# A change to a kernel

A Trainium2 kernel in raw Bass. Each change is traced through the code before it is run; then its result is given, and at the end why.

## The inputs

The reference program's inputs, by name, type and shape:

~~~text
L0_attn_input_states: float32 [2, 512, 512]
L0_attn_in_proj_w: float32 [18560, 512]
L0_attn_conv_w: float32 [10240, 1, 4]
L0_attn_conv_b: float32 [10240]
L0_attn_dt_bias: float32 [128]
L0_attn_A_log: float32 [128]
L0_attn_D: float32 [128]
L0_attn_norm_w: float32 [8192]
L0_attn_out_w: float32 [512, 8192]
L0_ffn_w1: float32 [1376, 512]
L0_ffn_w3: float32 [1376, 512]
L0_ffn_w2: float32 [512, 1376]
L0_ffn_lora_A1: float32 [16, 512]
L0_ffn_lora_B1: float32 [1376, 16]
L0_ffn_lora_A3: float32 [16, 512]
L0_ffn_lora_B3: float32 [1376, 16]
L0_ffn_lora_A2: float32 [16, 1376]
L0_ffn_lora_B2: float32 [512, 16]
~~~

## The kernel

This version passes the check below. Parts that the changes do not touch are left out, as marked.

~~~python
from contextlib import ExitStack
import concourse.bass as bass
from concourse import mybir
F32 = mybir.dt.float32
F32R = mybir.dt.float32r
ALU = mybir.AluOpType
ACT = mybir.ActivationFunctionType
P = 128
BATCH, SEQ, HID = 2, 512, 512
TOK = BATCH * SEQ
KT = HID // P
HEADS, HDIM, GROUPS = 128, 64, 8
GH = HEADS // GROUPS
GCH = GH * HDIM
CT = GCH // P
INTER = HEADS * HDIM
CHUNKS = TOK // P
SEQ_CHUNKS = SEQ // P
TILES = CT + 2
HALVES = TILES * BATCH
TAPS = 4
CONV = INTER + 2 * GROUPS * P
FFN = 1376
FT = -(-FFN // P)
FLAST = FFN - (FT - 1) * P
RANK = 16
LORA_SCALE = 32.0 / 16.0
EPS = 1e-5
QUARTERS = 4
QH = GH // QUARTERS
RING = 2
PIECE = KT * P
GATE_PIECES = KT * GCH // PIECE
WPIECES = GATE_PIECES + CT
QV = 2
FRAW = 4
FSPLIT = 8
FHID = 4
FLATE = 3
CB_AT, COPY_AT, SCORES_AT = 8, 11, 13
SILU_LAG = 3
EARLY = 2
LN_AT, ECUM_AT, TURN_COLS_AT, COLS_AT, FIRST_GAPS_AT = 1, (5, 7), (8, 10, 12, 14), (9, 11, 13, 15), 16
DT_AT, GAPS_TILE, SCORES_TILE = (1, 2), 7, 8
W_AT = [1 + w for w in range(GATE_PIECES)] + [1 + GATE_PIECES + w * 3 // 2 for w in range(CT)]
STACK = 3 * 2 * RANK
LA_COLS = KT * STACK + 2
NPAR = TILES * TAPS + TILES + CT
CONV_B0 = TILES * TAPS
NORM0 = CONV_B0 + TILES
CUM, DT, ELAST, ECUM = range(4)
def head_u(b):
    return 3 * b + 2
def head_dt(b):
    return 3 * BATCH + (4 + 2 * SEQ_CHUNKS) * b + 3
def head_cum(b):
    return head_dt(b) + 1 + SEQ_CHUNKS
def head_last(b):
    return head_cum(b) + SEQ_CHUNKS
def act_e(b):
    return BATCH + b + 1
def act_sig(b):
    return 2 * BATCH + 1 + b + 1
def act_ln(b):
    return 3 * BATCH + 1 + b + 1
def act_elast(b):
    return 4 * BATCH + 1 + 2 * (b + 1)
ACT_CDEC = act_elast(BATCH - 1) + 1
UP_ORDER = [(0, 0), (1, 0), (0, 1), (1, 1)] + [(m, b) for m in range(2, FT) for b in range(BATCH)]
def up_done(m):
    return UP_ORDER.index((m, BATCH - 1)) + 1
def rows_of(m):
    return P if m < FT - 1 else FLAST
def build(nc, x_in, wx_in, w_in, wdt_in, par_in, dt_bias_in, a_log_in, d_in,
          w1_in, w3_in, w2_in, la_in, lb_in, l2_in, out):
    rows_dram = nc.dram_tensor("cum_scratch", (CHUNKS, HEADS, P), F32, kind="Internal").ap()
    cols_dram = nc.dram_tensor("cols_scratch", (GROUPS, P, 4 * CHUNKS * GH), F32, kind="Internal").ap()
    cdec_dram = nc.dram_tensor("cdec_scratch", (HEADS, CHUNKS), F32, kind="Internal").ap()
    with ExitStack() as ctx:
        def sb(name, shape, dt=F32):
            return ctx.enter_context(nc.sbuf_tensor(name, shape, dt))
        def sem(name):
            return ctx.enter_context(nc.semaphore(name))
# ... lines 84 to 95 left out
        one = sb("one", [P, 1])
# ... lines 97 to 122 left out
        def tok(c):
            return slice(c * P, (c + 1) * P)
        def seq(b):
            return slice(b * SEQ, (b + 1) * SEQ)
# ... lines 127 to 130 left out
        WIDLE = len(w_raw)
        w_raw = w_raw + [raw_w[:, n, :] for n in range(WPIECES - WIDLE)]
        def xn(k, c):
            if k == 0:
                return skip[:, 0, (c % 2) * HID:(c % 2 + 1) * HID].rearrange("p (k t) -> p k t", k=KT)
            return x_ch[:, 0:KT, tok(c)]
# ... lines 137 to 155 left out
        a2 = [(skip[0:RANK, 1, :], y[0:RANK, :])[m // CT][:, (m % CT) * P:(m % CT) * P + rows_of(m)] for m in range(FT)]
        b2T = state[0:RANK, 512:1024]
        bank = [ctx.enter_context(nc.psum_tensor(f"bank{i}", [P, 512], F32)) for i in range(8)]
        proj, xt, yb, cbb, ob = bank[0:2], bank[2:4], bank[4:6], bank[6], bank[7]
# ... lines 160 to 162 left out
        def norm_bank(k, c):
            return (xt + yb)[c % 4] if k == 0 else cbb if c < CHUNKS - 1 else yb[1]
# ... lines 165 to 174 left out
        cum0_loaded = sem("cum0_loaded")
        f_loaded = [sem(f"f_loaded{i}") for i in range(FRAW)]
        w2_loaded = [sem(f"w2_loaded{i}") for i in range(FT)]
        lora_loaded = sem("lora_loaded")
        lora2_loaded = sem("lora2_loaded")
        out_stored = sem("out_stored")
        const_ready = sem("const_ready")
# ... lines 182 to 184 left out
        var_ready = sem("var_ready")
        inv_ready = sem("inv_ready")
        xn_ready = sem("xn_ready")
        xnT_psum = sem("xnT_psum")
# ... lines 189 to 239 left out
        lb_h_ready = sem("lb_h_ready")
        lb_l_ready = sem("lb_l_ready")
        low_psum = sem("low_psum")
        low_h_ready = sem("low_h_ready")
        low_l_ready = sem("low_l_ready")
        b2_scaled = sem("b2_scaled")
        lora_psum = sem("lora_psum")
        merged = sem("merged")
        fw_h_ready = sem("fw_h_ready")
        fw_l_ready = sem("fw_l_ready")
        w2_h_ready = sem("w2_h_ready")
        w2_l_ready = sem("w2_l_ready")
# ... lines 252 to 260 left out
        def n_state(c):
            return sum(1 for q in range(c) if q % SEQ_CHUNKS < SEQ_CHUNKS - 1)
        def n_inter(c):
            return sum(1 for q in range(c) if q % SEQ_CHUNKS > 0)
        def n_fade(c):
            return sum(1 for q in range(c) if 0 < q % SEQ_CHUNKS < SEQ_CHUNKS - 1)
        NSTATE, NINTER, NFADE = n_state(CHUNKS), n_inter(CHUNKS), n_fade(CHUNKS)
        def half(h):
            return slice(h * 512, (h + 1) * 512)
        def per_head(ap):
            return ap.rearrange("p (h d) -> p h d", h=ap.shape[1] // HDIM)
        def spread(ap, n):
            return ap.unsqueeze(2).broadcast_to([ap.shape[0], ap.shape[1], n])
        def cum_col(c, h):
            return cum0[:, h:h + 1] if c % CHUNKS == 0 else cols[:, CUM, c, h:h + 1]
        def w_part(w, gate_tile, out_tile):
            if w < GATE_PIECES:
                return gate_tile[:, w // 2, half(w % 2)]
            return out_tile[:, w - GATE_PIECES, :]
        def wx_slot(t):
            return (1 + t) % RING
        @block.sync
        def _(sp):
            def load_wx(g, t):
                sp.dma_start(raw_x[:, wx_slot(t), :], wx_in[g, t]).then_inc(wx_loaded[wx_slot(t)], 16)
            def load_w(g, w):
                sp.dma_start(w_raw[w], w_in[g, w]).then_inc(w_loaded[w], 16)
            def load_par(g):
                sp.dma_start(par[:, :], par_in[g]).then_inc(par_loaded, 16)
            def load_cols(g):
                sp.dma_start(cols[:, :, :, :].rearrange("p k c h -> p (k c h)"), cols_dram[g]).then_inc(cols_loaded, 16)
                rows = cdec_dram.rearrange("(g h) c -> g (h c)", g=GROUPS)[g]
                sp.dma_start(cdec[:, :, :].rearrange("p h c -> p (h c)"),
                             rows.unsqueeze(0).broadcast_to([P, GH * CHUNKS])).then_inc(cols_loaded, 16)
                sp.dma_start(d_row[:, :], d_in[g].unsqueeze(0).broadcast_to([P, GH])).then_inc(cols_loaded, 16)
            def load_cum0(g):
                sp.dma_start(cum0[:, :], cols_dram[g, :, 0:GH]).then_inc(cum0_loaded, 16)
            def store_rows(b):
                cs = slice(b * SEQ_CHUNKS, (b + 1) * SEQ_CHUNKS)
                sp.dma_start(rows_dram[cs].rearrange("c h t -> h c t"),
                             ncumT[:, seq(b)].rearrange("p (c t) -> p c t", c=SEQ_CHUNKS)).then_inc(rows_stored, 16)
            def load_decay(g, c, q):
                rows = rows_dram[c].rearrange("(n h) t -> n (h t)", h=QH)[g * QUARTERS + q]
                sp.dma_start(decay[:, q * QH:(q + 1) * QH, :].rearrange("p h t -> p (h t)"),
                             rows.unsqueeze(0).broadcast_to([P, QH * P])).then_inc(decay_loaded[q], 16)
# ... lines 306 to 323 left out
            def stream(g, t):
                if t + RING < TILES:
                    sp.wait_ge(wx_l_ready, g * TILES + t + 2)
                    load_wx(g, t + RING)
                if WIDLE + t < WPIECES:
                    sp.wait_ge(w_l_ready, g * WPIECES + t + 1)
                    load_w(g, WIDLE + t)
            def load_f(p):
                n = KT * rows_of(p // 2)
                src = (w1_in, w3_in)[p % 2][:, (p // 2) * PIECE:(p // 2) * PIECE + n]
                sp.dma_start(raw[:, p % FRAW, 0:n], src).then_inc(f_loaded[p % FRAW], 16)
            def scan(g, following):
                if following is not None:
                    sp.wait_ge(wx_l_ready, g * TILES + TILES + 1)
                    for t in range(RING):
                        load_wx(following, t)
                    sp.wait_ge(w_l_ready, g * WPIECES + WPIECES)
                    for w in range(RING):
                        load_w(following, w)
                    sp.wait_ge(x_ready, g * HALVES + HALVES)
                    load_cum0(following)
                    load_par(following)
                else:
                    sp.wait_ge(wx_l_ready, GROUPS * TILES + 1)
                    sp.wait_ge(w_l_ready, GROUPS * WPIECES)
                    for p in range(FRAW):
                        load_f(p)
                for c in range(CHUNKS):
                    for q in range(QUARTERS):
                        sp.wait_ge(y_psum, (g * CHUNKS + c) * QUARTERS + q + 1)
                        if c + 1 < CHUNKS:
                            load_decay(g, c + 1, q)
                        elif following is not None:
                            load_decay(following, 0, q)
                if following is not None:
                    for w in range(RING, RING + 2):
                        load_w(following, w)
                    sp.wait_ge(g_ready, g * CHUNKS + CHUNKS)
                    for w in range(RING + 2, RING + 8):
                        load_w(following, w)
                    load_cols(following)
                    sp.wait_ge(sq_ready, g * CHUNKS + CHUNKS)
                    for w in range(RING + 8, RING + 10):
                        load_w(following, w)
                    sp.wait_ge(gT_psum, g * (2 * CHUNKS) + 2 * CHUNKS)
                    for w in range(RING + 10, WIDLE):
                        load_w(following, w)
# ... lines 371 to 403 left out
            sp.wait_ge(gT_psum, GROUPS * CHUNKS * 2)
            sp.dma_start(b2T, l2_in[:, 0:HID]).then_inc(lora2_loaded, 16)
            sp.dma_start(skip[0:RANK, 1, :], l2_in[:, HID:HID + GCH]).then_inc(lora2_loaded, 16)
            sp.dma_start(y[0:RANK, 0:FFN - GCH], l2_in[:, HID + GCH:HID + FFN]).then_inc(lora2_loaded, 16)
            for m in range(FT):
                sp.dma_start(w2_raw[m][0:rows_of(m), :], w2_in[0:rows_of(m), m, :]).then_inc(w2_loaded[m], 16)
            for p in range(FRAW, 2 * FT):
                sp.wait_ge(fw_l_ready, p - FRAW + 1)
                load_f(p)
            out_t = out.rearrange("(c p) n -> c p n", p=P)
# ... lines 414 to 417 left out
        @block.gpsimd
        def _(pool):
            pool.memset(ident[:, :], 0.0).then_inc(pool_step, 1)
            pool.memset(causal[:, :], 1.0).then_inc(pool_step, 1)
            pool.memset(one[:, :], 1.0).then_inc(pool_step, 1)
            pool.memset(minus_half[:, :], -0.5).then_inc(pool_step, 1)
            pool.memset(eps[:, :], EPS).then_inc(pool_step, 1)
            pool.wait_ge(pool_step, 5)
            pool.affine_select(out=ident[:, :], in_=ident[:, :], compare_op=ALU.not_equal, fill=1.0, base=0,
                               pattern=[[-1, P]], channel_multiplier=1).then_inc(const_ready, 1)
            pool.affine_select(out=causal[:, :], in_=causal[:, :], compare_op=ALU.is_ge, fill=0.0, base=0,
                               pattern=[[1, P]], channel_multiplier=-1).then_inc(const_ready, 1)
            def norm_inverse(k, c):
                n = k * CHUNKS + c
                pool.wait_ge(moments_ready, n + 1)
                pool.tensor_tensor(inv_std[:, c:c + 1], moments[:, c, 1:2], eps[:, :], ALU.add).then_inc(var_ready, 1)
                pool.wait_ge(var_ready, n + 1)
                pool.tensor_tensor(inv_std[:, c:c + 1], inv_std[:, c:c + 1], minus_half[:, :], ALU.pow).then_inc(inv_ready, 1)
            def wx_low(g, t):
                pool.wait_ge(wx_h_ready, g * TILES + t + 2)
                s = wx_slot(t)
                pool.tensor_tensor(wx_l[:, s, :], raw_x[:, s, :], wx_h[:, s, :].bitcast(F32),
                                   ALU.subtract).then_inc(wx_l_ready, 1)
            def w_low(g, w):
                pool.wait_ge(w_h_ready, g * WPIECES + w + 1)
                if w >= GATE_PIECES:
                    n = NORM0 + w - GATE_PIECES
                    pool.tensor_tensor(w_raw[w], w_raw[w], par[:, n:n + 1].broadcast_to([P, PIECE]),
                                       ALU.mult).then_inc(ow_scaled, 1)
                    pool.wait_ge(ow_scaled, g * CT + w - GATE_PIECES + 1)
                dst, src = w_part(w, wg_l, ow_l), w_part(w, wg_h, ow_h)
                pool.tensor_tensor(dst, w_raw[w], src.bitcast(F32), ALU.subtract).then_inc(w_l_ready, 1)
            def skip_of(g, c):
                pool.wait_ge(x_copied, g * CHUNKS + c + 1)
                s = per_head(skip[:, c % 2, :])
                pool.tensor_tensor(s, s, spread(d_row[:, :], HDIM), ALU.mult).then_inc(skip_ready, 1)
            for c in range(CHUNKS):
                norm_inverse(0, c)
                if c == 5:
                    wx_low(0, -1)
            wx_low(0, 0)
            wx_low(0, 1)
            def weights(g):
                pool.wait_ge(par_loaded, g * 16 + 16)
                for n in range(HALVES):
                    if n % BATCH == 1 and n // BATCH + RING < TILES:
                        wx_low(g, n // BATCH + RING)
                    if n in W_AT:
                        w_low(g, W_AT.index(n))
            def fw_low(p):
                n = KT * rows_of(p // 2)
                pool.wait_ge(fw_h_ready, p + 1)
                pool.tensor_tensor(fw_l[:, p % FSPLIT, 0:n], raw[:, p % FRAW, 0:n], fw_h[:, p % FSPLIT, 0:n].bitcast(F32),
                                   ALU.subtract).then_inc(fw_l_ready, 1)
            def scan(g, last):
                pool.wait_ge(cols_loaded, g * 48 + 48)
                skip_of(g, 0)
                for c in range(CHUNKS):
                    if c + 1 < CHUNKS:
                        skip_of(g, c + 1)
                    pool.wait_ge(sq_ready, g * CHUNKS + c + 1)
                    if c >= 2:
                        pool.wait_ge(acc_ready, g * CHUNKS + c - 1)
                    pool.tensor_tensor(mean_sq[:, c % 2:c % 2 + 1], ssq[:, c % 2:c % 2 + 1], eps[:, :],
                                       ALU.add).then_inc(mean_ready, 1)
                    pool.wait_ge(mean_ready, g * CHUNKS + c + 1)
                    pool.tensor_tensor(rstd[:, c % 2:c % 2 + 1], mean_sq[:, c % 2:c % 2 + 1], minus_half[:, :],
                                       ALU.pow).then_inc(rstd_ready, 1)
                    if last and c > 0:
                        norm_inverse(1, c - 1)
                    if last and c == CHUNKS - 2:
                        fw_low(0)
                        fw_low(1)
                    if not last and c >= CHUNKS - RING:
                        wx_low(g, TILES + c - CHUNKS + RING)
            weights(0)
            with pool.Fori(0, GROUPS - 1) as g:
                scan(g, False)
                weights(g + 1)
            scan(GROUPS - 1, True)
            norm_inverse(1, CHUNKS - 1)
            pool.wait_ge(la_h_ready, 1)
            pool.tensor_tensor(la_l, la_raw, la_h.bitcast(F32), ALU.subtract).then_inc(la_l_ready, 1)
            fw_low(2)
            fw_low(3)
            pool.wait_ge(fw_l_ready, FRAW)
            pool.wait_ge(lb_h_ready, FT)
            for m in range(FT):
                mid = slice(2 * RANK, 4 * RANK)
                pool.tensor_tensor(lb[m][mid, :], lb_raw[mid, m * P:m * P + rows_of(m)], lb[m][mid, :].bitcast(F32),
                                   ALU.subtract).then_inc(lb_l_ready, 1)
            pool.wait_ge(lb_l_ready, FT)
            for p in range(FRAW, 2 * FT):
                fw_low(p)
            for m in range(FT):
                r, s = rows_of(m), (2 * FT + m) % FSPLIT
                pool.wait_ge(w2_h_ready, m + 1)
                pool.tensor_tensor(fw_l[0:r, s, :], w2_raw[m][0:r, :], fw_h[0:r, s, :].bitcast(F32),
                                   ALU.subtract).then_inc(w2_l_ready, 1)
        @block.scalar
        def _(act):
            def norm_high(k, c):
                act.wait_ge(xnT_psum, k * CHUNKS + c + 1)
                act.activation(x_h[:, :, tok(c)], norm_bank(k, c)[:, :].rearrange("p (k t) -> p k t", k=KT),
                               ACT.Copy).then_inc(x_h_ready, 1)
            def wx_high(g, t):
                s = wx_slot(t)
                if t < 0:
                    act.wait_ge(wx_loaded[s], 16)
                elif s == wx_slot(-1):
                    act.wait_ge(wx_loaded[s], g * (16 * TILES // RING) + 16 * ((t + 1) // RING) + 16)
                else:
                    act.wait_ge(wx_loaded[s], g * (16 * TILES // RING) + 16 * (t // RING) + 16)
                if t >= RING:
                    act.wait_ge(proj_ready, g * HALVES + BATCH * (t - RING + 1))
                act.activation(wx_h[:, s, :], raw_x[:, s, :], ACT.Copy).then_inc(wx_h_ready, 1)
            def w_high(g, w):
                act.wait_ge(w_loaded[w], g * 16 + 16)
                if w < GATE_PIECES:
                    last = act.activation(w_part(w, wg_h, ow_h), w_raw[w], ACT.Copy)
                else:
                    n = NORM0 + w - GATE_PIECES
                    last = act.activation(w_part(w, wg_h, ow_h), w_raw[w], ACT.Copy, scale=par[:, n:n + 1])
                last.then_inc(w_h_ready, 1)
            for c in range(CHUNKS):
                norm_high(0, c)
                if c == 1:
                    wx_high(0, -1)
            wx_high(0, 0)
            act.wait_ge(small_loaded, 32)
            for b in range(BATCH):
                act.wait_ge(dt_psum, b + 1)
                act.activation(absz[:, seq(b)], dt_bank[b][:, :], ACT.Abs, bias=dt_bias[:, :]).then_inc(act_head, 1)
            for b in range(BATCH):
                act.wait_ge(act_head, b + 1)
                act.activation(expz[:, seq(b)], absz[:, seq(b)], ACT.Exp, scale=-1.0).then_inc(act_head, 1)
            act.activation(a_pos[:, :], a_log[:, :], ACT.Exp).then_inc(act_head, 1)
            wx_high(0, 1)
            for b in range(BATCH):
                act.activation(sigz[:, seq(b)], absz[:, seq(b)], ACT.Sigmoid).then_inc(act_head, 1)
            def head(n):
                if n == LN_AT:
                    act.wait_ge(act_head, act_sig(BATCH - 1))
                    for b in range(BATCH):
                        act.wait_ge(dve_head, head_u(b))
                        act.activation(lnp[:, seq(b)], onep[:, seq(b)], ACT.Ln).then_inc(act_head, 1)
                if n in ECUM_AT:
                    b = ECUM_AT.index(n)
                    act.wait_ge(dve_head, head_last(b))
                    act.activation(ecumT[:, seq(b)], ncumT[:, seq(b)], ACT.Exp, scale=-1.0).then_inc(act_head, 1)
                    act.activation(elastT[:, seq(b)], fix[:, seq(b)], ACT.Exp).then_inc(act_head, 1)
                    if b == BATCH - 1:
                        act.activation(cdecT[:, :], ncumT.rearrange("p (c t) -> p c t", c=CHUNKS)[:, :, P - 1], ACT.Exp,
                                       scale=-1.0).then_inc(act_head, 1)
                if n in COLS_AT:
                    k = COLS_AT.index(n)
                    if k == 0:
                        act.wait_ge(w_l_ready, RING + 4)
                    for b in range(BATCH):
                        m = k * BATCH + b
                        act.wait_ge(cols_psum, m + 1)
                        if m >= 4:
                            act.wait_ge(cols_stored[m % 4], 16)
                        src = xt[b][:, :].rearrange("p (c g h) -> p g c h", c=SEQ_CHUNKS, g=GROUPS)
                        dst = colsT[m % 4].rearrange("p (g c h) -> p g c h", g=GROUPS, c=SEQ_CHUNKS)
                        if m == 0:
                            act.activation(cum0[:, :], src[:, 0, 0, :], ACT.Copy, scale=-1.0)
                        act.activation(dst, src, ACT.Copy, scale=-1.0 if k == CUM else 1.0).then_inc(cols_out, 1)
                if n == FIRST_GAPS_AT:
                    gaps_of(0, 0)
                    exp_of(0, 0)
            def tap_of(g, n):
                t = n // BATCH
                if n >= 4:
                    act.wait_ge(x_ready, g * HALVES + n - 3)
                act.wait_ge(proj_ready, g * HALVES + n + 1)
                act.activation(conv[:, n % 4, :], conv_bank[n % 4][:, :], ACT.Identity,
                               bias=par[:, CONV_B0 + t:CONV_B0 + t + 1],
                               scale=par[:, t * TAPS + TAPS - 1:t * TAPS + TAPS]).then_inc(tap_ready, 1)
            def silu_of(g, n):
                t, b = n // BATCH, n % BATCH
                act.wait_ge(conv_ready, g * HALVES + n + 1)
                dst = bcT[:, t, :] if t < 2 else x_ch[:, t - 2, :]
                act.activation(dst[:, seq(b)], conv[:, n % 4, :], ACT.Silu).then_inc(x_ready, 1)
            def copy_x(g, c):
                if c >= 2:
                    act.wait_ge(y_sum, g * CHUNKS + c - 1)
                act.wait_ge(xdt_ready, g * CHUNKS + c + 1)
                for h in range(2):
                    last = act.activation(skip[:, c % 2, half(h)], xt[h][:, :], ACT.Copy)
                last.then_inc(x_copied, 1)
            def copy_b(g, c):
                act.wait_ge(cb_psum, g * CHUNKS + c + 1)
                act.wait_ge(cb_ready, g * CHUNKS + c + 1)
                act.activation(b_tok[:, c % 2, :], cbb[:, P:2 * P], ACT.Copy).then_inc(b_tok_ready, 1)
            def gaps_of(g, c):
                if c == CHUNKS:
                    act.wait_ge(cum0_loaded, g * 16 + 16)
                for q in range(QUARTERS):
                    act.wait_ge(decay_loaded[q], g * (16 * CHUNKS) + 16 * c + 16)
                    for h in range(q * QH + QV, (q + 1) * QH):
                        last = act.activation(decay[:, h, :], decay[:, h, :], ACT.Relu, bias=cum_col(c, h))
                    last.then_inc(gap_act, 1)
            def exp_of(g, c):
                for q in range(QUARTERS):
                    act.wait_ge(gap_act, (g * CHUNKS + c) * QUARTERS + q + 1)
                    act.wait_ge(gap_dve, (g * CHUNKS + c) * QUARTERS + q + 1)
                    d = decay[:, q * QH:(q + 1) * QH, :]
                    act.activation(d, d, ACT.Exp, scale=-1.0).then_inc(exp_ready, 1)
            def gate_of(g, c):
                if c > 0:
                    act.wait_ge(g_ready, g * CHUNKS + c)
                    act.wait_ge(sq_ready, g * CHUNKS + c)
                act.wait_ge(gate_psum, g * CHUNKS + c + 1)
                for h in range(2):
                    last = act.activation(sg[:, half(h)], proj[h][:, :], ACT.Silu)
                last.then_inc(sg_ready, 1)
            def gT_high(g, c):
                for h in range(2):
                    act.wait_ge(gT_psum, (g * CHUNKS + c) * 2 + h + 1)
                    act.activation(gT_h[:, h * 4:h * 4 + 4, :], yb[h][:, :].rearrange("p (k t) -> p k t", k=4),
                                   ACT.Copy).then_inc(gT_h_ready, 1)
            def fw_high(p):
                n = KT * rows_of(p // 2)
                act.wait_ge(f_loaded[p % FRAW], 16 * (p // FRAW) + 16)
                if p == 0:
                    act.wait_ge(gate_psum, GROUPS * CHUNKS)
                if p == FSPLIT - 1:
                    act.wait_ge(low_psum, 2 * BATCH - 2)
                if p >= FSPLIT:
                    act.wait_ge(h_psum, up_done((p - FSPLIT) // 2))
                act.activation(fw_h[:, p % FSPLIT, 0:n], raw[:, p % FRAW, 0:n], ACT.Copy).then_inc(fw_h_ready, 1)
            def convolve(g, beside=None):
                act.wait_ge(par_loaded, g * 16 + 16)
                for n in range(HALVES + SILU_LAG):
                    if n < HALVES:
                        tap_of(g, n)
                    if n >= SILU_LAG:
                        silu_of(g, n - SILU_LAG)
                    if n < HALVES and n % BATCH == 1 and n // BATCH + RING < TILES:
                        wx_high(g, n // BATCH + RING)
                    if n in W_AT:
                        w_high(g, W_AT.index(n))
                    if n == COPY_AT:
                        copy_b(g, 0)
                    if n == HALVES - 1:
                        act.wait_ge(cols_loaded, g * 48 + 48)
                    if beside:
                        beside(n)
                act.wait_ge(w_l_ready, g * WPIECES + WPIECES)
                gate_of(g, 0)
                copy_x(g, 0)
            def scan(g, last):
                for c in range(CHUNKS):
                    if c + 1 < CHUNKS:
                        copy_x(g, c + 1)
                        copy_b(g, c + 1)
                    act.wait_ge(g_ready, g * CHUNKS + c + 1)
                    if c >= 2:
                        act.wait_ge(mean_ready, g * CHUNKS + c - 1)
                    act.activation(sg[:, :], y[:, :], ACT.Square, scale=GCH ** -0.5,
                                   accum_out=ssq[:, c % 2:c % 2 + 1]).then_inc(sq_ready, 1)
                    gT_high(g, c)
                    if last and c > 1:
                        norm_high(1, c - 2)
                    if not last and c >= CHUNKS - RING:
                        wx_high(g, TILES + c - CHUNKS + RING)
                    if c + 1 < CHUNKS or not last:
                        gaps_of(g, c + 1)
                        exp_of(g, c + 1)
                    if c + 1 < CHUNKS:
                        gate_of(g, c + 1)
                    if last and c == CHUNKS - 2:
                        fw_high(0)
                        fw_high(1)
            convolve(0, head)
            with act.Fori(0, GROUPS - 1) as g:
                scan(g, False)
                convolve(g + 1)
            scan(GROUPS - 1, True)
            act.wait_ge(lora_loaded, 32)
            act.activation(la_h, la_raw, ACT.Copy).then_inc(la_h_ready, 1)
            act.activation(lb_raw, lb_raw, ACT.Copy, scale=LORA_SCALE).then_inc(lb_scaled, 1)
            def hid_high(m):
                r = rows_of(m)
                act.wait_ge(hidden_ready, up_done(m))
                if m >= FHID:
                    act.wait_ge(f_step, m - FHID + 1)
                act.activation(hid_h[0:r, m % FHID, :], hidden[m][0:r, :], ACT.Copy).then_inc(hid_h_ready, 1)
            def w2_high(m):
                r, p = rows_of(m), 2 * FT + m
                if m < FSPLIT:
                    act.wait_ge(h_psum, up_done((p - FSPLIT) // 2))
                else:
                    act.wait_ge(f_step, m - FSPLIT + 1)
                act.wait_ge(merged, m + 1)
                act.activation(fw_h[0:r, p % FSPLIT, :], w2_raw[m][0:r, :], ACT.Copy).then_inc(w2_h_ready, 1)
            fw_high(2)
            fw_high(3)
            norm_high(1, CHUNKS - 2)
            act.wait_ge(o_psum, GROUPS * CHUNKS)
            act.wait_ge(lb_scaled, 1)
            for m in range(FT):
                act.activation(lb[m], lb_raw[:, m * P:m * P + rows_of(m)], ACT.Copy).then_inc(lb_h_ready, 1)
            def low_high(b):
                act.wait_ge(low_psum, b + 1)
                for k in range(2):
                    act.activation(low[k][:, seq(b)], low_bank[b][0:STACK, :], ACT.Copy,
                                   scale=masks[0:STACK, k:k + 1]).then_inc(low_h_ready, 1)
            low_high(0)
            norm_high(1, CHUNKS - 1)
            act.wait_ge(lora2_loaded, 48)
            act.activation(b2T, b2T, ACT.Copy, scale=LORA_SCALE).then_inc(b2_scaled, 1)
            for n, (t, b) in enumerate(UP_ORDER):
                m, r = n // BATCH, rows_of(t)
                if n == 1:
                    low_high(1)
                act.wait_ge(h_psum, n + 1)
                if n >= 2:
                    act.wait_ge(hidden_ready, n - 1)
                act.activation(silu1[0:r, n % 2, :], proj[n % 2][0:r, :], ACT.Silu).then_inc(h_silu, 1)
                if n % BATCH == 0:
                    continue
                if m + 2 < FT:
                    fw_high(2 * m + 4)
                    fw_high(2 * m + 5)
                if 0 < m <= FHID:
                    hid_high(m - 1)
                if m >= FT - 2:
                    w2_high(m - FT + 2)
            for m in range(FT):
                if m >= 2:
                    w2_high(m)
                if m >= FHID:
                    hid_high(m)
        @block.vector
        def _(dve):
            def norm_moments(k, c):
                n = k * CHUNKS + c
                if k == 0:
                    dve.wait_ge(x_loaded[c], 16)
                else:
                    dve.wait_ge(acc_ready, (GROUPS - 1) * CHUNKS + c + 1)
                dve.bn_stats(stats[:, c, :], acc[:, c, :]).then_inc(stats_ready, 1)
                dve.wait_ge(stats_ready, n + 1)
                dve.bn_aggr(moments[:, c, :], stats[:, c, :]).then_inc(moments_ready, 1)
            def norm_apply(k, c):
                n = k * CHUNKS + c
                dve.wait_ge(inv_ready, n + 1)
                if k == 0 and c >= 2:
                    dve.wait_ge(xnT_psum, c - 1)
                dve.tensor_scalar(xn(k, c), acc[:, c, :].rearrange("p (k t) -> p k t", k=KT), moments[:, c, 0:1],
                                  inv_std[:, c:c + 1], ALU.subtract, ALU.mult).then_inc(xn_ready, 1)
            def norm_low(k, c):
                dve.wait_ge(x_h_ready, k * CHUNKS + c + 1)
                dve.tensor_tensor(x_l[:, :, tok(c)], norm_bank(k, c)[:, :].rearrange("p (k t) -> p k t", k=KT),
                                  x_h[:, :, tok(c)].bitcast(F32), ALU.subtract).then_inc(x_l_ready, 1)
            for i in range(CHUNKS + 3):
                if i < CHUNKS:
                    norm_moments(0, i)
                if i >= 3:
                    norm_low(0, i - 3)
                if 1 <= i <= CHUNKS:
                    norm_apply(0, i - 1)
            done = [0]
            def step(ins):
                done[0] += 1
                ins.then_inc(dve_head, 1)
                return done[0]
            def after(n):
                dve.wait_ge(dve_head, n)
            for b in range(BATCH):
                v = seq(b)
                dve.wait_ge(act_head, act_e(b))
                step(dve.tensor_scalar(dtT[:, v], dt_bank[b][:, :], dt_bias[:, :], 0.0, ALU.add, ALU.max))
                n = step(dve.tensor_scalar(onep[:, v], expz[:, v], 1.0, None, ALU.add))
                assert n == head_u(b)
                after(n)
                step(dve.scalar_tensor_tensor(out=fix[:, v], in0=onep[:, v], scalar=-1.0, in1=expz[:, v],
                                              op0=ALU.add, op1=ALU.subtract))
            def head(t):
                if t in DT_AT:
                    b = DT_AT.index(t)
                    v = seq(b)
                    dve.wait_ge(const_ready, 2)
                    dve.wait_ge(act_head, act_ln(b))
                    after(3 * (b + 1))
                    after(step(dve.tensor_tensor(fix[:, v], fix[:, v], sigz[:, v], ALU.mult)))
                    after(step(dve.tensor_tensor(fix[:, v], lnp[:, v], fix[:, v], ALU.subtract)))
                    n = step(dve.tensor_tensor(dtT[:, v], dtT[:, v], fix[:, v], ALU.add))
                    assert n == head_dt(b)
                    after(n)
                    after(step(dve.tensor_scalar(dA[:, v], dtT[:, v], a_pos[:, :], None, ALU.mult)))
# ... lines 811 to 819 left out
                if t == GAPS_TILE:
                    dve.wait_ge(cols_out, 1)
                    prepare_gaps(0, 0)
            def prepare_x(g, c):
                dve.wait_ge(xt_ready, g * CHUNKS + c + 1)
                for h in range(2):
                    last = dve.tensor_tensor(per_head(xdt[:, c % 2, half(h)]), per_head(xt[h][:, :]),
                                             spread(cols[:, DT, c, h * 8:h * 8 + 8], HDIM), ALU.mult)
                last.then_inc(xdt_ready, 1)
            def prepare_xw(g, c):
                if c % SEQ_CHUNKS == SEQ_CHUNKS - 1:
                    return
                dve.wait_ge(xdt_ready, g * CHUNKS + c + 1)
                if n_state(c) > 0:
                    dve.wait_ge(st_psum, g * NSTATE + n_state(c))
                last = dve.tensor_tensor(per_head(xw[:, :]), per_head(xdt[:, c % 2, :]),
                                         spread(cols[:, ELAST, c, :], HDIM), ALU.mult)
                last.then_inc(xw_ready, 1)
            def prepare_cb(g, c):
                dve.wait_ge(cb_psum, g * CHUNKS + c + 1)
                dve.tensor_tensor(cb[:, c % 2, :], cbb[:, 0:P], causal[:, :], ALU.mult).then_inc(cb_ready, 1)
            def prepare_gaps(g, c):
                if c == CHUNKS:
                    dve.wait_ge(cum0_loaded, g * 16 + 16)
                for q in range(QUARTERS):
                    dve.wait_ge(decay_loaded[q], g * (16 * CHUNKS) + 16 * c + 16)
                    for h in range(q * QH, q * QH + QV):
                        last = dve.tensor_scalar(decay[:, h, :], decay[:, h, :], cum_col(c, h), 0.0,
                                                 ALU.add, ALU.max)
                    last.then_inc(gap_dve, 1)
            def prepare_scores(g, c):
                dve.wait_ge(cb_ready, g * CHUNKS + c + 1)
                for q in range(QUARTERS):
                    dve.wait_ge(exp_ready, (g * CHUNKS + c) * QUARTERS + q + 1)
                    d = decay[:, q * QH:(q + 1) * QH, :]
                    dve.tensor_tensor(d, d, cb[:, c % 2, :].unsqueeze(1).broadcast_to([P, QH, P]),
                                      ALU.mult).then_inc(score_ready, 1)
            def scale_across(g, c):
                if c % SEQ_CHUNKS == 0:
                    return
                dve.wait_ge(z_psum, g * NINTER + n_inter(c) + 1)
                for h in range(2):
                    last = dve.tensor_tensor(per_head(proj[h][:, :]), per_head(proj[h][:, :]),
                                             spread(cols[:, ECUM, c, h * 8:h * 8 + 8], HDIM), ALU.mult)
                last.then_inc(z_ready, 1)
            def combine(g, c):
                dve.wait_ge(skip_ready, g * CHUNKS + c + 1)
                if c > 0:
                    dve.wait_ge(sq_ready, g * CHUNKS + c)
                    dve.wait_ge(gT_psum, (g * CHUNKS + c) * 2)
                for h in range(2):
                    dve.wait_ge(y_psum, (g * CHUNKS + c) * QUARTERS + (h + 1) * (QUARTERS // 2))
                    last = dve.tensor_tensor(y[:, half(h)], yb[h][:, :], skip[:, c % 2, half(h)], ALU.add)
                last.then_inc(y_sum, 1)
                scale_across(g, c)
                fade_state(g, c)
                dve.wait_ge(y_sum, g * CHUNKS + c + 1)
                if c % SEQ_CHUNKS > 0:
                    dve.wait_ge(z_ready, g * NINTER + n_inter(c) + 1)
                    for h in range(2):
                        last = dve.tensor_tensor(y[:, half(h)], y[:, half(h)], proj[h][:, :], ALU.add)
                    last.then_inc(y_total, 1)
                    dve.wait_ge(y_total, g * NINTER + n_inter(c) + 1)
                dve.wait_ge(sg_ready, g * CHUNKS + c + 1)
                dve.tensor_tensor(y[:, :], y[:, :], sg[:, :], ALU.mult).then_inc(g_ready, 1)
            def fade_state(g, c):
                if not 0 < c % SEQ_CHUNKS < SEQ_CHUNKS - 1:
                    return
                dve.wait_ge(z_psum, g * NINTER + n_inter(c) + 1)
                dve.wait_ge(state_ready, g * NSTATE + n_state(c))
                dve.tensor_tensor(per_head(state[:, :]), per_head(state[:, :]), spread(cdec[:, :, c], HDIM),
                                  ALU.mult).then_inc(state_decayed, 1)
            def advance_state(g, c):
                if c % SEQ_CHUNKS == SEQ_CHUNKS - 1:
                    return
                fade = c % SEQ_CHUNKS > 0
                dve.wait_ge(st_psum, g * NSTATE + n_state(c) + 1)
                if fade:
                    dve.wait_ge(state_decayed, g * NFADE + n_fade(c) + 1)
                for h in range(2):
                    if fade:
                        last = dve.tensor_tensor(state[:, half(h)], state[:, half(h)], xt[h][:, :], ALU.add)
                    else:
                        last = dve.tensor_copy(state[:, half(h)], xt[h][:, :])
                last.then_inc(state_ready, 1)
            def accumulate(g, c):
                dve.wait_ge(o_psum, g * CHUNKS + c + 1)
                dve.wait_ge(rstd_ready, g * CHUNKS + c + 1)
                dve.scalar_tensor_tensor(out=acc[:, c, :], in0=ob[:, :], scalar=rstd[:, c % 2:c % 2 + 1], in1=acc[:, c, :],
                                         op0=ALU.mult, op1=ALU.add).then_inc(acc_ready, 1)
            def gT_low(g, c):
                for h in range(2):
                    dve.wait_ge(gT_h_ready, (g * CHUNKS + c) * 2 + h + 1)
                    ks = slice(h * 4, h * 4 + 4)
                    dve.tensor_tensor(gT_l[:, ks, :], yb[h][:, :].rearrange("p (k t) -> p k t", k=4),
                                      gT_h[:, ks, :].bitcast(F32), ALU.subtract).then_inc(gT_l_ready, 1)
            def convolve(g, scores_tile, beside=None):
                for t in range(TILES):
                    order = [(s, b) for s in range(1, TAPS) for b in range(BATCH)]
                    if t == TILES - 1:
                        order = [(s, b) for b in range(BATCH) for s in range(1, TAPS)]
                    for s, b in order:
                        n = t * BATCH + b
                        w = par[:, t * TAPS + TAPS - 1 - s:t * TAPS + TAPS - s]
                        if s == 1:
                            dve.wait_ge(tap_ready, g * HALVES + n + 1)
                        else:
                            before = sum(1 for q in order[:order.index((s - 1, b)) + 1] if q[0] < TAPS - 1)
                            dve.wait_ge(tap_step, (g * TILES + t) * (BATCH * (TAPS - 2)) + before)
                        dve.scalar_tensor_tensor(out=conv[:, n % 4, s:], in0=conv_bank[n % 4][:, 0:SEQ - s], scalar=w,
                                                 in1=conv[:, n % 4, s:], op0=ALU.mult, op1=ALU.add
                                                 ).then_inc(conv_ready if s == TAPS - 1 else tap_step, 1)
                    if t == CB_AT // BATCH:
                        prepare_cb(g, 0)
                    if beside:
                        beside(t)
                    if t == scores_tile:
                        prepare_scores(g, 0)
                dve.wait_ge(w_l_ready, g * WPIECES + WPIECES)
                dve.wait_ge(cols_loaded, g * 48 + 48)
                prepare_x(g, 0)
                prepare_xw(g, 0)
            def scan(g, last):
                for c in range(CHUNKS):
                    if c + 1 < CHUNKS:
                        prepare_x(g, c + 1)
                        prepare_cb(g, c + 1)
                    combine(g, c)
                    advance_state(g, c)
                    gT_low(g, c)
                    if last and c > 1:
                        norm_low(1, c - 2)
                    if c + 1 < CHUNKS or not last:
                        prepare_gaps(g, c + 1)
                    if c + 1 < CHUNKS:
                        prepare_xw(g, c + 1)
                    if c > 0:
                        accumulate(g, c - 1)
                        if last:
                            norm_moments(1, c - 1)
                    if c + 1 < CHUNKS:
                        prepare_scores(g, c + 1)
                    if last and c > 0:
                        norm_apply(1, c - 1)
                accumulate(g, CHUNKS - 1)
            convolve(0, SCORES_TILE, head)
            with dve.Fori(0, GROUPS - 1) as g:
                scan(g, False)
                convolve(g + 1, SCORES_AT // BATCH)
            scan(GROUPS - 1, True)
            def low_low(b):
                bot = slice(4 * RANK, STACK)
                dve.wait_ge(low_h_ready, b * 2 + 2)
                for k in range(2):
                    dve.scalar_tensor_tensor(out=low[k][bot, seq(b)], in0=low_bank[b][bot, :], scalar=masks[bot, k:k + 1],
                                             in1=low[k][bot, seq(b)].bitcast(F32), op0=ALU.mult,
                                             op1=ALU.subtract).then_inc(low_l_ready, 1)
            norm_moments(1, CHUNKS - 1)
            norm_low(1, CHUNKS - 2)
            norm_apply(1, CHUNKS - 1)
            low_low(0)
            norm_low(1, CHUNKS - 1)
            def merge(m):
                r = rows_of(m)
                dve.wait_ge(lora_psum, m + 1)
                dve.wait_ge(w2_loaded[m], 16)
                w = w2_raw[m][0:r, :]
                dve.tensor_tensor(w, w, (cbb, ob)[m % 2][0:r, :], ALU.add).then_inc(merged, 1)
            def hid_low(m):
                r = rows_of(m)
                dve.wait_ge(hid_h_ready, m + 1)
                dve.tensor_tensor(hid_l[0:r, m % FHID, :], hidden[m][0:r, :], hid_h[0:r, m % FHID, :].bitcast(F32),
                                  ALU.subtract).then_inc(hid_l_ready, 1)
            for n, (t, b) in enumerate(UP_ORDER):
                m, r = n // BATCH, rows_of(t)
                if n == 1:
                    low_low(1)
                dve.wait_ge(h_silu, n + 1)
                dve.tensor_tensor(hidden[t][0:r, seq(b)], xt[n % 2][0:r, :], silu1[0:r, n % 2, :],
                                  ALU.mult).then_inc(hidden_ready, 1)
                if n % BATCH == 0:
                    continue
                merge(m)
                if 0 < m <= FHID:
                    hid_low(m - 1)
            for m in range(FHID, FT):
                hid_low(m)
            for c in range(CHUNKS):
                dve.wait_ge(f_psum, c + 1)
                dve.tensor_tensor(acc[:, c, :], bank[c][:, :], acc[:, c, :], ALU.add).then_inc(result_ready, 1)
        @block.tensor
        def _(pe):
            def split_product(dst, terms, more=False):
                for k, (wh, wl, xh, xl) in enumerate(terms):
                    pe.matmul(dst, wh, xh, start=(k == 0), stop=False)
                    pe.matmul(dst, wh, xl, start=False, stop=False)
                    last = pe.matmul(dst, wl, xh, start=False, stop=(k == len(terms) - 1 and not more))
                return last
            def norm_transpose(k, c):
                pe.wait_ge(xn_ready, k * CHUNKS + c + 1)
                if k == 0 and c >= 4:
                    pe.wait_ge(x_l_ready, c - 3)
                for q in range(KT):
                    last = pe.transpose(norm_bank(k, c)[:, tok(q)], xn(k, c)[:, q, :], ident[:, :])
                last.then_inc(xnT_psum, 1)
            def wx_product(dst, t, b):
                s = wx_slot(t)
                return split_product(dst, [(wx_h[:, s, tok(q)], wx_l[:, s, tok(q)], x_h[:, q, seq(b)], x_l[:, q, seq(b)])
                                           for q in range(KT)])
            pe.wait_ge(const_ready, 2)
            for c in range(CHUNKS - 1):
                norm_transpose(0, c)
            pe.wait_ge(wx_l_ready, 1)
            for b in range(BATCH):
# ... lines 1034 to 1037 left out
            def turn_cols(n):
                if n not in TURN_COLS_AT:
                    return
                k = TURN_COLS_AT.index(n)
# ... lines 1042 to 1073 left out
            def match(g, c):
                if c == 0:
                    pe.wait_ge(x_ready, g * HALVES + 2 * BATCH)
                else:
                    pe.wait_ge(b_tok_ready, g * CHUNKS + c)
                pe.matmul(cbb[:, 0:P], bcT[:, 0, tok(c)], bcT[:, 1, tok(c)], start=True, stop=True)
                pe.transpose(cbb[:, P:2 * P], bcT[:, 0, tok(c)], ident[:, :]).then_inc(cb_psum, 1)
# ... lines 1081 to 1110 left out
            def turn_g(g, c):
                pe.wait_ge(g_ready, g * CHUNKS + c + 1)
                for h in range(2):
                    for k in range(4):
                        last = pe.transpose(yb[h][:, tok(k)], y[:, tok(h * 4 + k)], ident[:, :])
                    last.then_inc(gT_psum, 1)
# ... lines 1117 to 1124 left out
            def project_in(g, n):
                t, b = n // BATCH, n % BATCH
                if b == 0:
                    pe.wait_ge(wx_l_ready, g * TILES + t + 2)
                if n >= 4:
                    pe.wait_ge(conv_ready, g * HALVES + n - 3)
                wx_product(conv_bank[n % 4][:, :], t, b).then_inc(proj_ready, 1)
            def convolve(g, first, beside=None):
                for n in range(first, HALVES):
                    project_in(g, n)
                    if n == CB_AT:
                        match(g, 0)
                    if beside:
                        beside(n)
                gate(g, 0, (0,))
                turn_x(g, 0)
                gate(g, 0, (1,))
            def scan(g, last):
                for c in range(CHUNKS):
                    if c == 0:
                        inside(g, c)
                    if c + 1 < CHUNKS:
                        turn_x(g, c + 1)
                        if last and c > 2:
                            pe.wait_ge(x_l_ready, CHUNKS + c - 2)
                        match(g, c + 1)
                    if c > 0:
                        inside(g, c)
                        across(g, c)
                    if c == 0:
                        gate(g, 1, (0,))
                    new_state(g, c)
                    if c > 0:
                        project_out(g, c - 1)
                    if last and c > 1:
                        pe.wait_ge(b_tok_ready, g * CHUNKS + min(c + 2, CHUNKS))
                        norm_transpose(1, c - 2)
                    turn_g(g, c)
                    if c + 1 < CHUNKS:
                        gate(g, c + 1, (0, 1) if c > 0 else (1,))
# ... lines 1165 to 1172 left out
            def low_product(b):
                pe.wait_ge(x_l_ready, CHUNKS + SEQ_CHUNKS * (b + 1))
                split_product(low_bank[b][0:STACK, :], [
                    (la_h[:, q * STACK:(q + 1) * STACK], la_l[:, q * STACK:(q + 1) * STACK], x_h[:, q, seq(b)], x_l[:, q, seq(b)])
                    for q in range(KT)]).then_inc(low_psum, 1)
            def second_lora(m):
                if m >= 2:
                    pe.wait_ge(merged, m - 1)
                pe.matmul((cbb, ob)[m % 2][0:rows_of(m), :], a2[m], b2T, start=True, stop=True).then_inc(lora_psum, 1)
            def up(n):
                t, b = UP_ORDER[n]
                r = rows_of(t)
                pe.wait_ge(fw_l_ready, 2 * t + 2)
                if n >= 2:
                    pe.wait_ge(hidden_ready, n - 1)
# ... lines 1188 to 1191 left out
            def up_lora(n):
                t, b = UP_ORDER[n]
                for k, dst in enumerate((proj[n % 2], xt[n % 2])):
                    last = pe.matmul(dst[0:rows_of(t), :], lb[t], low[k][:, seq(b)], start=False, stop=True)
                last.then_inc(h_psum, 1)
# ... lines 1197 to 1207 left out
            norm_transpose(1, CHUNKS - 1)
            pe.wait_ge(b2_scaled, 1)
            pe.wait_ge(acc_ready, GROUPS * CHUNKS)
            pe.wait_ge(x_l_ready, 2 * CHUNKS - 1)
# ... lines 1212 to 1221 left out
            def second(m, c):
                r, s = rows_of(m), (2 * FT + m) % FSPLIT
                a, b = hid_h[0:r, m % FHID, tok(c)], hid_l[0:r, m % FHID, tok(c)]
                pe.matmul(bank[c][:, :], a, fw_h[0:r, s, :], start=(m == 0), stop=False)
                pe.matmul(bank[c][:, :], a, fw_l[0:r, s, :], start=False, stop=False)
                return pe.matmul(bank[c][:, :], b, fw_h[0:r, s, :], start=False, stop=(m == FT - 1))
# ... lines 1228 to 1243 left out
def kernel(**inputs):
# ... lines 1245 to 1250 left out
    def grouped(rows):
        tail = rows.shape[1:]
        x = rows[:INTER].reshape(GROUPS, CT, P, *tail)
        b = rows[INTER:INTER + GROUPS * P].reshape(GROUPS, 1, P, *tail)
        c = rows[INTER + GROUPS * P:].reshape(GROUPS, 1, P, *tail)
        return np.concatenate([b, c, x], axis=1)
# ... lines 1257 to 1263 left out
    def up_tiles(w):
        full = (FT - 1) * P
        head = w[:full].reshape(FT - 1, P, KT, P).transpose(3, 0, 2, 1).reshape(P, -1)
        tail = w[full:].reshape(FLAST, KT, P).transpose(2, 1, 0).reshape(P, -1)
        return np.concatenate([head, tail], axis=1)
    def down_tiles(w):
        t = np.zeros((FT * P, w.shape[0]), w.dtype)
        t[:FFN] = w.T
        return t.reshape(FT, P, -1).transpose(1, 0, 2)
# ... lines 1273 to 1297 left out
    args = [nc.dram_tensor(k, v.shape, mybir.dt.from_np(v.dtype), kind="ExternalInput").ap() for k, v in arrays.items()]
    args.append(nc.dram_tensor("out", (TOK, HID), F32, kind="ExternalOutput").ap())
# ... lines 1300 to 1303 left out
~~~

## The check

Each version is built for the chip and then run in the instruction-level simulator with its race detector on. The run must end, and the outputs must be finite and agree with the reference within bounds. A version can fail by a data race, a semaphore race, a deadlock, NaN or inf, wrong values, a read of memory that it has not written, or a refusal by the build. The simulator fills memory that was never written with NaN and refuses most reads of bytes that still belong to an earlier tile.

## Change 1, to the kernel above

~~~diff
--- before.py
+++ after.py
@@ -495,12 +495,12 @@
                 scan(g, False)
                 weights(g + 1)
             scan(GROUPS - 1, True)
-            norm_inverse(1, CHUNKS - 1)
             pool.wait_ge(la_h_ready, 1)
             pool.tensor_tensor(la_l, la_raw, la_h.bitcast(F32), ALU.subtract).then_inc(la_l_ready, 1)
             fw_low(2)
             fw_low(3)
-            pool.wait_ge(fw_l_ready, FRAW)
+            norm_inverse(1, CHUNKS - 1)
+            pool.wait_ge(inv_ready, 2 * CHUNKS)
             pool.wait_ge(lb_h_ready, FT)
             for m in range(FT):
                 mid = slice(2 * RANK, 4 * RANK)
@@ -672,6 +672,8 @@
                     if c + 1 < CHUNKS:
                         copy_x(g, c + 1)
                         copy_b(g, c + 1)
+                    if c + 1 < CHUNKS or not last:
+                        gaps_of(g, c + 1)
                     act.wait_ge(g_ready, g * CHUNKS + c + 1)
                     if c >= 2:
                         act.wait_ge(mean_ready, g * CHUNKS + c - 1)
@@ -683,7 +685,6 @@
                     if not last and c >= CHUNKS - RING:
                         wx_high(g, TILES + c - CHUNKS + RING)
                     if c + 1 < CHUNKS or not last:
-                        gaps_of(g, c + 1)
                         exp_of(g, c + 1)
                     if c + 1 < CHUNKS:
                         gate_of(g, c + 1)
@@ -719,6 +720,8 @@
             act.wait_ge(lb_scaled, 1)
             for m in range(FT):
                 act.activation(lb[m], lb_raw[:, m * P:m * P + rows_of(m)], ACT.Copy).then_inc(lb_h_ready, 1)
+            act.wait_ge(lora2_loaded, 48)
+            act.activation(b2T, b2T, ACT.Copy, scale=LORA_SCALE).then_inc(b2_scaled, 1)
             def low_high(b):
                 act.wait_ge(low_psum, b + 1)
                 for k in range(2):
@@ -726,8 +729,6 @@
                                    scale=masks[0:STACK, k:k + 1]).then_inc(low_h_ready, 1)
             low_high(0)
             norm_high(1, CHUNKS - 1)
-            act.wait_ge(lora2_loaded, 48)
-            act.activation(b2T, b2T, ACT.Copy, scale=LORA_SCALE).then_inc(b2_scaled, 1)
             for n, (t, b) in enumerate(UP_ORDER):
                 m, r = n // BATCH, rows_of(t)
                 if n == 1:
@@ -946,11 +947,11 @@
                         prepare_cb(g, c + 1)
                     combine(g, c)
                     advance_state(g, c)
+                    if c + 1 < CHUNKS or not last:
+                        prepare_gaps(g, c + 1)
                     gT_low(g, c)
                     if last and c > 1:
                         norm_low(1, c - 2)
-                    if c + 1 < CHUNKS or not last:
-                        prepare_gaps(g, c + 1)
                     if c + 1 < CHUNKS:
                         prepare_xw(g, c + 1)
                     if c > 0:
~~~

### Trace

1. The hunks, in order.
   - Pool tail: `norm_inverse(1, CHUNKS - 1)` moves behind `la_l` and `fw_low(2)`, `fw_low(3)`. `wait_ge(fw_l_ready, FRAW)` becomes `wait_ge(inv_ready, 2 * CHUNKS)`.
   - Scalar scan: `gaps_of(g, c + 1)` moves ahead of the `g_ready` wait (decay, cum0/cols, gap_act).
   - Scalar tail (two hunks): the `lora2_loaded` wait and the `b2T` scaling move ahead of `low_high(0)`.
   - Vector scan: `prepare_gaps` moves ahead of `gT_low`.

2. Can pool now starve? It first needs `la_h_ready` 1. Scalar gives that after its last scan and `lora_loaded` 32, then runs `fw_high(2)` and `fw_high(3)`, which wait only for `f_loaded[2]` and `f_loaded[3]` at 16. Only afterwards does scalar enter `norm_high(1, 6)`. Pool therefore gets `fw_h_ready` 3 and 4 without the last inverse. The DMAs behind `lora_loaded` are in left-out sync lines; nothing printed makes them need `inv_ready` 16.

3. Does the inverse still arrive? It has n = 15 and waits `moments_ready` 16. Vector issues `norm_moments(1, 7)` straight after its last scan, before `norm_low(1, 6)`. The add makes `var_ready` 16 and the pow makes `inv_ready` 16, so the new wait is reachable exactly. `norm_apply(1, 7)` waits for that same 16. No printed step leading to `la_h_ready` requires chunk 7 normalized.

4. What did the dropped `fw_l_ready` 4 protect? The following loop reads `lb_raw` and `lb[m]` and writes the middle rows of `lb[m]`. Scalar already writes every `lb[m]` after `o_psum` and `lb_scaled`, with no wait on `fw_l_ready`, so `lb` cannot share bytes with operands of `fw_low(2)` or `fw_low(3)` without a race in the original. The consumer of what `fw_low` writes names `fw_l_ready` (`up` waits `2 * t + 2`), and so do the reloads of `raw` (they wait `p - FRAW + 1`). The Trainium skill's GPSIMD reference says consecutive Pool instructions are no barrier between cores. Here elementwise work stays on its own partitions, and add to pow has its `var_ready` wait. `lb` is guarded by `lb_h_ready` 11. Each core also reaches pow only after its shares of the preceding instructions, and pow completes when all cores have.

5. Scalar `gaps_of`, c = 0: it needs decay for chunk 1, loaded after `y_psum` of chunk 0, quarter by quarter. PE runs `inside(g, 0)` first, using scores from before the scan. Scalar work now behind the gaps is Square(0), `gT_high(0)`, `exp_of(1)` and `gate_of(1)`; does `y_psum` 1..4 need any? The preceding `copy_x(1)` and `copy_b(1)` remain ahead, and PE reaches inside(0) before turn_x(1).

6. Middle, c = 3: PE does turn_x(4), match(4), inside(3). `match(4)` waits `b_tok_ready` 3+g*8, from an earlier copy. In the last group it also waits `x_l_ready` 9, meaning normalization chunk 0, finished in iteration 2 on both engines. Reusing `yb` needs gT work of chunk 2, also already issued in iteration 2. Details of inside and turn_x are left out, but nothing printed feeds them from scalar's now-later chunk-3 work.

7. Last trip, c = 7 outside the final group: the gaps use `cum0`. Sync issued `load_cum0(following)` before its decay loop, after `x_ready` (g+1)*20 and finished weight splits. `load_decay(following, 0, q)` follows `y_psum` of chunk 7. Both precede `load_cols`, so no cycle through `g_ready` arises. In the final group the c = 7 call is skipped.

8. Is decay overwritten while in use? Each `decay_loaded[q]` count is 16*c+16 past the group base, and its DMA follows the matmul reading that quarter. Scalar takes heads 2 and 3 of each quarter, vector heads 0 and 1. `exp_of` waits both counters. `cols` is replaced only after the last `g_ready`, which follows `sg_ready` 8 and thus scalar's `gaps_of(g, 7)`.

9. Vector: `combine(c)` already waits all `y_psum` of chunk c, so `prepare_gaps(c + 1)` needs only DMA completion and, at c = 7, the available `cum0`. `gT_low(c)` then waits `gT_h_ready`; scalar passes its own gaps independently of vector's. `yb` stays unreleased until `gT_l_ready`. No crossed wait.

10. `b2T`: the three loads follow `gT_psum` 128, which the last `turn_g` supplies. Scalar has passed `o_psum` 64, and project_out(7) consumes that turned chunk. The 48 count covers all three DMAs, and PE reads `b2T` after `b2_scaled`. Neither `low_high(0)` nor `norm_high(1, 7)` feeds those loads. The in-place Copy retains its DMA guard.

11. Weighing: the riskiest new access is scalar's early write of decay for c+1, closed by `act.wait_ge(decay_loaded[q], ...)` behind sync's `y_psum` wait. The removed pool wait carries no dependency in printed code. Residual doubt lies in the unseen sync lines before the LoRA loads. The forecast is a pass.

Verdict before the run: it passes the check (chance of passing: 87 in 100).

### Result

The version passed the check.

## Why change 1 passed

A near version failed with a data race:

~~~text
RaceCondition: Serialization hazard (Pool instruction with Q7 core 2 reading SBUF partitions 32-47 then Pool instruction with Q7 core 0 reading SBUF partitions 32-47): the earlier instruction is Pool instruction #514 and engine Pool is only synchronized with Pool instructions through #513 when the current instruction issues; two Q7 cores both reading, or both writing, the same 16 SBUF partitions at the same time can corrupt data and hang the Pool engine (seen on trn2 hardware). Make the Pool engine wait for the earlier instruction's completion before it issues the current one.
Earlier instruction:
[cut]
~~~

From that version to this one:

~~~diff
--- before.py
+++ after.py
@@ -501,5 +501,5 @@
             fw_low(3)
             norm_inverse(1, CHUNKS - 1)
-            pool.wait_ge(fw_l_ready, FRAW)
+            pool.wait_ge(inv_ready, 2 * CHUNKS)
             pool.wait_ge(lb_h_ready, FT)
             for m in range(FT):
~~~

The weak point is the first `lb[m][mid, :]` subtract on Pool. `mid` is `slice(2 * RANK, 4 * RANK)`, partitions 32 to 63. Q7 cores are counted from the operand's start partition (settled fact), so core 0 reads 32-47 there. In a full 128-partition instruction core 2 reads 32-47. The rule, stated by the message, is that Pool must wait for the earlier instruction to complete before the later one is issued.

In the passing version the last full-height instruction before the loop is the `ALU.pow` in `norm_inverse(1, CHUNKS - 1)`. It makes `inv_ready` 16, and `pool.wait_ge(inv_ready, 2 * CHUNKS)` waits for exactly 16. The near version had `pool.wait_ge(fw_l_ready, FRAW)` there instead, which covers `fw_low(3)` but not the later pow. The message reports Pool synchronized through #513 with #514 outstanding. Likely #513 is the add, covered by `wait_ge(var_ready, n + 1)`, #514 the pow, and the current instruction the first `lb` subtract. Before the change `fw_low(3)` stood last, so `fw_l_ready` 4 was the right fence. Every loop trip uses the same start, 32, so the core mapping does not shift between trips.

On a chip. No chip run of this version is shown, and a pass in the simulator leaves that open.

The trace in hindsight. The forecast was right, but the trace missed the main risk. Step 4 says "Here elementwise work stays on its own partitions"; in fact 32-47 belong to core 2 in the 128-partition pow and to core 0 in the `mid` subtract. Step 11 says "The removed pool wait carries no dependency in printed code"; it fenced `fw_low(3)` against that subtract, and the `inv_ready` wait now fences the pow. Step 6 says "`match(4)` waits `b_tok_ready` 3+g*8"; the code gives g*8+4. Steps 5, 6 and 8 lean on left-out parts of `inside` and `turn_x`, and steps 2 and 11 on unseen LoRA loads. The pass settles those doubts for the simulator's check. Step 3's reachable count of 16 is correct and is the fence that decided the case.

To carry over. When Pool instructions are reordered before one whose operands start at a different partition, check that a Pool wait covers the last preceding instruction whose cores touch the same 16 partitions. A wait on the semaphore of the instruction that used to stand last does not cover a newly placed one.
